# A change to a kernel

A Trainium2 kernel in Tile for eight cores. Each change is traced through the code before it is run; then its result is given, and at the end why.

## The inputs

From the reference program:

~~~python
kernel_name = 'mk_adaln_d1_jaxref_r8_6dfbe1'
~~~

The reference program's inputs, by name, type and shape, before any split over the cores:

~~~text
L0_attn_x: bfloat16 [4, 512, 128]
L0_attn_Wqkv: bfloat16 [384, 128]
L0_attn_bqkv: bfloat16 [384]
L0_attn_gq: bfloat16 [128]
L0_attn_gk: bfloat16 [128]
L0_attn_Wout: bfloat16 [128, 128]
L0_attn_bout: bfloat16 [128]
L0_attn_gout: bfloat16 [128]
L0_ffn_w_router: bfloat16 [8, 128]
L0_ffn_w_gate: bfloat16 [8, 256, 128]
L0_ffn_w_up: bfloat16 [8, 256, 128]
L0_ffn_w_down: bfloat16 [8, 128, 256]
L0_ffn_ln_gamma: bfloat16 [128]
L0_ffn_ln_beta: bfloat16 [128]
L0_c: bfloat16 [4, 128]
L0_wmod: bfloat16 [128, 768]
~~~

## The kernel

This version passes the check below. Lines that stand in the diff are not repeated here, as marked.

~~~python
import numpy as np
import concourse.bass as bass
from concourse import mybir
from concourse.libnrt import (
    PhysicalAddress,
    get_dma_mask_from_physical,
    logical_to_physical_core_id,
)
from concourse.masks import make_identity
F32 = mybir.dt.float32
BF16 = mybir.dt.bfloat16
ACT = mybir.ActivationFunctionType
ALU = mybir.AluOpType
P = 128
GROUPS = [list(range(8))]
NW = (4, 2, 2, 3, 4)
def input_shard_spec():
    return {
        "L0_attn_x": (("core_a", "core_b"), None, None),
        "L0_c": (("core_a", "core_b"), None),
    }
def _const_pack():
    eye = np.eye(P, dtype=np.float32)
    swap = np.roll(eye, 64, axis=1)
    kd_head = (np.arange(P) % 64) // 4
    vd_head = np.arange(P) // 8
    mask = (kd_head[:, None] == vd_head[None, :]).astype(np.float32)
    mask16 = (kd_head[:, None] == np.arange(16)[None, :]).astype(np.float32)
    return np.concatenate([eye, swap, 0.5 * eye, mask, mask16], axis=1)
def _rope():
    inv = 1.0 / (10000.0 ** (np.arange(0, 8, 2, dtype=np.float32) / 8.0))
    f = np.outer(np.arange(512, dtype=np.float32), inv).astype(np.float32)
# ... lines 33 to 47 stand in the diff
    def as_row(ap):
        return ap.rearrange("(o d) -> o d", o=1)
    def as_col(ap):
        return ap.rearrange("(p o) -> p o", o=1)
    with (
        tc.sbuf_pool(name="sb", bufs=1) as sb,
        tc.sbuf_pool(name="wk", bufs=3) as wk,
# ... lines 55 to 62 stand in the diff
            psml = p1.tile([P, 512], F32, tag="sml", name="psml")
            pdm = p1.tile([P, 512], F32, tag="dm", name="pdm")
            used = [0]
            def small(w, name):
                used[0] += w
                return psml[:, used[0] - w : used[0]]
            xs = t_([P, 4, P], BF16, "xs")
            ccol = t_([P, 1], BF16, "ccol")
            wmod = t_([P, 768], BF16, "wmod")
            wq = t_([P, 3, P], BF16, "wq")
            ident = t_([P, P], BF16, "ident")
            cp = t_([P, 528], BF16, "cp")
            eyeswap, ihalf = cp[:, 0:256], cp[:, 256:384]
            mask, mask16 = cp[:, 384:512], cp[:, 512:528]
            bv = t_([1, P], BF16, "bv")
            cols = t_([P, 4], BF16, "cols")
            gob = t_([P, 2], BF16, "gob")
            bo = t_([1, P], BF16, "bo")
            gbt = t_([P, 2, P], BF16, "gbt")
            wo = t_([P, 2, P], BF16, "wo")
            wr = t_([8, P], BF16, "wr")
            ropek = t_([P, 2, 2, 256], BF16, "ropek")
            ropeq = t_([P, 2, 256], BF16, "ropeq")
            x_o = t_([P, 2, P], BF16, "x_o")
            wgT = t_([P, 1, 2048], BF16, "wgT")
            wuT = t_([P, 1, 2048], BF16, "wuT")
            wdT = t_([P, 2, 1024], BF16, "wdT")
            epsc = t_([P, 5], F32, "epsc")
            V.memset(epsc[:, 0:1], 1e-5)
            zt = t_([P, 512], BF16, "zt")
            V.memset(zt[:], 0.0)
            V.memset(epsc[:, 1:2], 1.1920929e-07)
            V.memset(epsc[:, 2:3], 1.1920929e-07 * 1e-12)
            V.memset(epsc[:, 3:4], float(np.exp(-1.0)))
# ... lines 97 to 135 stand in the diff
            def rsqrt(out, in_, scale, eps):
                n = in_.shape[-1]
                sd = wk.tile([P, 4], F32, name="sd")
                S.activation(sd[:, 0:n], in_, ACT.Sqrt, scale=scale, bias=eps)
                return lambda: V.reciprocal(out, sd[:, 0:n])
            keep_warm(4)
            halfp = T.partition_id() % 2
            keep_warm(NW[0])
            sw = t_([P, 2], F32, "sw")
            sc32 = t_([P, 1], F32, "sc32")
            sc2 = t_([P, 2], BF16, "sc2")
# ... lines 147 to 159 stand in the diff
            xn = t_([P, 4, P], BF16, "xn")
            hT = t_([P, 4, P], BF16, "hT")
            def norm(i):
                V.tensor_scalar(xn[:, i, :], xs[:, i, :], mv[:, i, 0:1], rs[:, i : i + 1], op0=ALU.subtract, op1=ALU.mult)
            for i in (0, 1):
                V.bn_stats(st[:, i, :], xs[:, i, :])
# ... lines 166 to 246 stand in the diff
            sqq = t_([P, 256], BF16, "sqq")
            prod = t_([P, 2, 2, 256], BF16, "prod")
# ... lines 249 to 285 stand in the diff
                G.tensor_scalar(w[1][:, 0:n], ab, 0.5, None, op0=ALU.max)
                G.tensor_tensor(out, w[0][:, 0:n], w[1][:, 0:n], op=ALU.mult)
            gac = t_([P, 3], F32, "gac")
            gates(gac[:, 0:1], ga_, gaa[:], 1)
            G.tensor_tensor(gac[:, 1:2], gac[:, 0:1], gob[:, 0:1], op=ALU.mult)
            G.tensor_tensor(gac[:, 2:3], gac[:, 1:2], gob[:, 1:2], op=ALU.mult)
            gbc = t_([P, 1], BF16, "gbc")
            G.tensor_copy(gbc[:], gac[:, 2:3])
# ... lines 294 to 301 stand in the diff
            pkv = A([P, 129], F32, "pkv")
            for i in range(4):
                T.matmul(pkv[:], lhsT=kf[:, i, :], rhs=v1[:, i, :], start=(i == 0), stop=(i == 3))
            kvm = t_([P, 144], BF16, "kvm")
# ... lines 306 to 343 stand in the diff
            V.reciprocal(rden[:], den[:])
            at = t_([P, 2, P], BF16, "at")
            atT = t_([P, 256], BF16, "atT")
            paT = [A([P, P], BF16, f"paT{i}") for i in range(2)]
            po = [A([P, 256], F32, f"po{i}") for i in range(2)]
            for i in range(2):
                V.tensor_tensor(at[:, i, :].rearrange("p (h e) -> p h e", h=16), pden[:, i, 0:128].rearrange("p (h e) -> p h e", h=16), rden[:, i, :].unsqueeze(2).to_broadcast([P, 16, 8]), op=ALU.mult)
# ... lines 351 to 357 stand in the diff
            V.tensor_copy(atT[:, 128:256], paT[1][:])
            so = t_([P, 2], F32, "so")
            junk = t_([P, P], BF16, "junk")
            rro = t_([P, 2], F32, "rro")
            x2 = t_([P, 2, P], F32, "x2")
            st2 = t_([P, 2, 6], F32, "st2")
            mv2 = t_([P, 2, 2], F32, "mv2")
            rs2 = t_([P, 2], F32, "rs2")
            xh = t_([P, 2, P], BF16, "xh")
            h2T = t_([P, 2, P], BF16, "h2T")
            x2b = t_([P, 2, P], F32, "x2b")
            lg = t_([P, 2, 8], F32, "lg")
            mx = t_([P, 2, 8], F32, "mx")
            sm = t_([P, 2, 1], F32, "sm")
            z = t_([P, 2, 8], F32, "z")
            th = t_([P, 2, 8], F32, "th")
            ge = t_([P, 2, 8], F32, "ge")
            rw = t_([P, 2, 8], BF16, "rw")
            ro = []
            for i in range(2):
                T.matmul(po[i][:], lhsT=atT[:, i * 128 : i * 128 + 128], rhs=woT[:], start=False, stop=True)
            for i in range(2):
# ... lines 380 to 392 stand in the diff
            G.tensor_copy(woR[:, 0, :], rt[:, 1, :])
            G.tensor_tensor(woR[:, 1, :], rt[:, 1, :], woR[:, 0, :], op=ALU.subtract)
            ppr = small(16, "ppr")
            for i in range(2):
                for k in range(2):
                    T.matmul(ppr[:, 8 * i : 8 * i + 8], lhsT=atT[:, i * 128 : i * 128 + 128], rhs=woR[:, k, :], start=(k == 0), stop=(k == 1))
            gbr = t_([P, P], F32, "gbr")
            gates(gbr[:], gr[:], gm[:], P)
            gbg = t_([P, P], F32, "gbg")
# ... lines 402 to 456 stand in the diff
                    T.matmul(prw[:, k, :], lhsT=rw[:, i, 4 * s + k : 4 * s + k + 1].to_broadcast([P, P]), rhs=ihalf, start=True, stop=True)
            def scale(i, s, a, b):
                rwb = wk.tile([P, 4, P], BF16, name="rwb")
                S.activation(rwb[:, a:b, :], prws[i, s][:, a:b, :], ACT.Copy)
                for k in range(a, b, 2):
                    G.tensor_tensor(xsc[:, i, 4 * s + k : 4 * s + k + 2, :], h2T[:, i : i + 1, :].to_broadcast([P, 2, P]), rwb[:, k : k + 2, :], op=ALU.mult)
            def scale_v(i):
                V.tensor_tensor(xsc[:, i, 0:2, :], h2T[:, i : i + 1, :].to_broadcast([P, 2, P]), prws[i, 0][:, 0:2, :], op=ALU.mult)
            def up(u):
                i, q = u // 4, u % 4
                pu_ = A([P, 4, P], F32, "pu_")
                for j in range(4):
                    T.matmul(pu_[:, j, :], lhsT=wuT[:, 0, (4 * q + j) * 128 : (4 * q + j) * 128 + 128], rhs=xsc[:, i, 2 * q + j // 2, :], start=True, stop=True)
                hh = hhs[u] = wk.tile([P, 4, P], BF16, name="hh")
                V.tensor_tensor(hh[:].rearrange("p j c -> p (j c)"), sgs[u][:], pu_[:].rearrange("p j c -> p (j c)"), op=ALU.mult)
            def down(u):
                i, q = u // 4, u % 4
                if q == 0:
                    ys.append(p1.tile([P, P], F32, tag=["dm", "sml"][i], name=f"y{i}"))
                for j in range(4):
                    e, c = 2 * q + j // 2, j % 2
                    T.matmul(ys[i][:], lhsT=hhs[u][:, j, :], rhs=wdT[:, c, e * 128 : e * 128 + 128], start=(q == 0 and j == 0), stop=(q == 3 and j == 3))
# ... lines 479 to 531 stand in the diff
            V.bn_aggr(mvy[:, 1, :], sty[:, 1, :])
# ... lines 533 to 553 stand in the diff
~~~

## The check

Each version is built for the chip and then run in the instruction-level simulator with its race detector on. The run must end, and the outputs must be finite and agree with the reference within bounds. A version can fail by a data race, a semaphore race, a deadlock, NaN or inf, wrong values, a read of memory that it has not written, or a refusal by the build. The simulator fills memory that was never written with NaN and refuses most reads of bytes that still belong to an earlier tile. Tile gives a tile its slot at its first write; tiles of one tag take their slots in the order in which the code first writes them, while other ready work may be reordered; a deadlock over slots is found when the kernel is built. The race detector takes semaphore waits and drains, with what follows from them, as order. Queue order serves between TensorE's matmuls and transposes, except in the row-tile case below; on another engine it does not order a compute instruction's write after an earlier compute instruction's read, whatever the distance. It also counts as data races, when nothing orders them, two engines on one PSUM bank and 32-partition quadrant, reads included; two matmuls from different row tiles of one tiling mode into one bank and quadrant; and two Pool instructions in which different Q7 cores both read or both write the same 16 partitions, the cores being counted from each operand's start partition. A wait on an engine's compute instruction covers its earlier compute instructions. Most reads of SBUF or PSUM bytes last written under another tensor's name are refused, padding included.

## Change 1, to the kernel above

~~~diff
--- before.py
+++ after.py
@@ -33,15 +33,18 @@
     c, s = np.tile(np.cos(f), (1, 32)), np.tile(np.sin(f), (1, 32))
     s[:, 64:] *= -1.0
     t = np.stack([c, s])
-    t = t.reshape(2, 2, P, 2, P).transpose(1, 4, 0, 3, 2)
-    return np.ascontiguousarray(t.reshape(2 * P, 512))
+    k = t.reshape(2, 2, P, 2, P).transpose(1, 4, 0, 3, 2)
+    q = t.reshape(2, 2, 256, P).transpose(1, 3, 0, 2)
+    return np.ascontiguousarray(k.reshape(2 * P, 512)), np.ascontiguousarray(q.reshape(2 * P, 512))
 def kernel(tc, ins, outs):
     import ml_dtypes
     nc = tc.nc
     V, S, T, G, SP = nc.vector, nc.scalar, nc.tensor, nc.gpsimd, nc.sync
     bf = ml_dtypes.bfloat16
     cpack_d = nc.inline_tensor(_const_pack().astype(bf), name="cpack")
-    rope_d = nc.inline_tensor(_rope().astype(bf), name="rope")
+    rope_k, rope_q = _rope()
+    ropek_d = nc.inline_tensor(rope_k.astype(bf), name="rope_k")
+    ropeq_d = nc.inline_tensor(rope_q.astype(bf), name="rope_q")
     x_d, out_d = ins["L0_attn_x"], outs[0]
     wqkv_d = ins["L0_attn_Wqkv"]
     bqkv_d = ins["L0_attn_bqkv"]
@@ -55,8 +58,8 @@
     ):
         def t_(shape, dt, name):
             return sb.tile(shape, dt, name=name)
-        gath = t_([P, 8, 256], BF16, "gath")
-        mine = t_([P, 256], BF16, "mine")
+        gath = [nc.dram_tensor(f"gath{i}", [8, P, P], BF16) for i in range(2)]
+        mine = [t_([P, P], BF16, f"mine{i}") for i in range(2)]
         with tc.manual_schedule(), tc.psum_pool(name="ps", bufs=6) as ps, tc.psum_pool(name="p1", bufs=1) as p1:
             def A(shape, dt, name):
                 return ps.tile(shape, dt, tag="a", name=name)
@@ -97,39 +100,36 @@
             V.memset(epsc[:, 4:5], -0.5)
             eps_ln, eps_rms, eps_q = epsc[:, 0:1], epsc[:, 1:2], epsc[:, 2:3]
             x_v = x_d[0, :, :].rearrange("(h p t) d -> p h t d", h=2, p=P, t=2)
+            warm = t_([P, 3], F32, "warm")
+            S.activation(warm[:, 0:1], eps_ln, ACT.Sqrt)
             with nc.allow_non_contiguous_dma(reason="small vectors"):
-                for h in range(2):
-                    SP.dma_start(xs[:, 2 * h : 2 * h + 2, :], x_v[:, h, :, :])
-                S.dma_start(ccol[:], as_col(ins["L0_c"][0, :]))
-                G.dma_start(wmod[:], ins["L0_wmod"][:, :])
+                G.dma_start(wmod[:, 0:256], ins["L0_wmod"][:, 0:256])
+                SP.dma_start(xs[:, 0:2, :], x_v[:, 0, :, :])
+                SP.dma_start(ccol[:], as_col(ins["L0_c"][0, :]))
+                SP.dma_start(xs[:, 2:4, :], x_v[:, 1, :, :])
                 SP.dma_start(wq[:], wqkv_d[:, :].rearrange("(j c) d -> c j d", j=3))
-                S.dma_start(cols[:, 0:2], bqkv_d[0:256].rearrange("(j p) -> p j", j=2))
-                S.dma_start(cols[:, 2:3], as_col(ins["L0_attn_gq"][:]))
-                S.dma_start(cols[:, 3:4], as_col(ins["L0_attn_gk"][:]))
+                SP.dma_start(cols[:, 0:2], bqkv_d[0:256].rearrange("(j p) -> p j", j=2))
                 SP.dma_start(cp[:], cpack_d[:, :])
-                SP.dma_start(ropek[:].rearrange("p h s t -> p h (s t)"), rope_d[:, :].rearrange("(h p) n -> p h n", h=2))
+                SP.dma_start(ropek[:].rearrange("p h s t -> p h (s t)"), ropek_d[:, :].rearrange("(h p) n -> p h n", h=2))
                 SP.dma_start(bv[:], as_row(bqkv_d[256:384]))
                 half = SP.partition_id() % 2
-                SP.dma_start(ropeq[:], rope_d[bass.ds(half * 128, 128), :].rearrange("p (s c) -> p s c", s=2))
-                SP.dma_start(x_o[:], x_d[0, bass.ds(half * 256, 256), :].rearrange("(p t) d -> p t d", t=2))
+                SP.dma_start(ropeq[:], ropeq_d[bass.ds(half * 128, 128), :].rearrange("p (s c) -> p s c", s=2))
+                SP.dma_start(x_o[:], x_d[0, bass.ds(half * 256, 256), :].rearrange("(t p) d -> p t d", t=2))
                 SP.dma_start(wo[:, 0, :], ins["L0_attn_Wout"][:, :])
                 SP.dma_start_transpose(wgT[:], ins["L0_ffn_w_gate"][:, :, :].rearrange("e f d -> (e f) d"))
                 SP.dma_start_transpose(wuT[:], ins["L0_ffn_w_up"][:, :, :].rearrange("e f d -> (e f) d"))
                 SP.dma_start_transpose(wdT[:], ins["L0_ffn_w_down"][:, :, :].rearrange("e d f -> (e d) f"))
-            warm = t_([P, 3], F32, "warm")
-            S.activation(warm[:, 0:1], eps_ln, ACT.Sqrt)
+                for g in gath:
+                    SP.dma_start(g[:].rearrange("r p d -> (r p d)").rearrange("(p b f) -> p b f", p=P, b=2), zt[:].unsqueeze(1).to_broadcast([P, 2, 512]))
             make_identity(nc, ident[:])
-            onesf = t_([P, P], F32, "onesf")
-            V.memset(onesf[:], 1.0)
-            meanf = t_([P, P], F32, "meanf")
-            V.memset(meanf[:], -1.0 / P)
+            onesb = t_([P, P], BF16, "onesb")
+            V.memset(onesb[:], 1.0)
             ones_row = t_([1, P], BF16, "ones_row")
             V.memset(ones_row[:], 1.0)
             ones_col = t_([P, 1], BF16, "ones_col")
             V.memset(ones_col[:], 1.0)
             v1 = t_([P, 4, 129], BF16, "v1")
             V.memset(v1[:, :, 128:129], 1.0)
-            V.memset(gath[:], 0.0)
             def keep_warm(n, w=512):
                 for _ in range(n):
                     T.matmul(pdm[:, 0:w], lhsT=zt[:, 0:128], rhs=zt[:, 0:w], start=True, stop=True)
@@ -147,13 +147,14 @@
             st = t_([P, 4, 6], F32, "st")
             mv = t_([P, 4, 2], F32, "mv")
             rs = t_([P, 4], F32, "rs")
-            cf = t_([P, 1], F32, "cf")
             with nc.allow_non_contiguous_dma(reason="small vectors"):
+                G.dma_start(cols[:, 2:3], as_col(ins["L0_attn_gq"][:]))
+                G.dma_start(cols[:, 3:4], as_col(ins["L0_attn_gk"][:]))
+                G.tensor_tensor(sw[:, 0:1], epsc[:, 3:4], ccol[:], op=ALU.pow)
+                G.dma_start(wmod[:, 256:768], ins["L0_wmod"][:, 256:768])
+                G.dma_start(wr[:], ins["L0_ffn_w_router"][:, :])
                 G.dma_start(gob[:, 0:1], as_col(ins["L0_attn_gout"][:]))
-                G.tensor_copy(cf[:], ccol[:])
-                G.tensor_tensor(sw[:, 0:1], epsc[:, 3:4], cf[:], op=ALU.pow)
                 G.dma_start(gob[:, 1:2], as_col(ins["L0_attn_bout"][:]))
-                G.dma_start(wr[:], ins["L0_ffn_w_router"][:, :])
                 G.dma_start(bo[:], as_row(ins["L0_attn_bout"][:]))
                 for i, n in enumerate(["L0_ffn_ln_gamma", "L0_ffn_ln_beta"]):
                     G.dma_start(gbt[:, i, :], as_row(ins[n][:]).to_broadcast([P, P]))
@@ -166,81 +167,73 @@
             for i in (0, 1):
                 V.bn_aggr(mv[:, i, :], st[:, i, :])
             r01 = rsqrt(rs[:, 0:2], mv[:, 0:2, 1], 1.0, eps_ln)
-            for i in (2, 3):
-                V.bn_stats(st[:, i, :], xs[:, i, :])
+            V.bn_stats(st[:, 2, :], xs[:, 2, :])
+            V.tensor_scalar(sw[:, 1:2], sw[:, 0:1], 1.0, None, op0=ALU.add)
+            V.bn_stats(st[:, 3, :], xs[:, 3, :])
+            V.reciprocal(sw[:, 1:2], sw[:, 1:2])
             r01()
-            for i in (2, 3):
-                V.bn_aggr(mv[:, i, :], st[:, i, :])
+            V.bn_aggr(mv[:, 2, :], st[:, 2, :])
+            V.tensor_tensor(sc32[:], ccol[:], sw[:, 1:2], op=ALU.mult)
+            V.bn_aggr(mv[:, 3, :], st[:, 3, :])
             r23 = rsqrt(rs[:, 2:4], mv[:, 2:4, 1], 1.0, eps_ln)
+            V.tensor_copy(sc2[:, 0:1], sc32[:])
             norm(0)
-            V.tensor_scalar(sw[:, 1:2], sw[:, 0:1], 1.0, None, op0=ALU.add)
+            V.tensor_tensor(sc2[:, 1:2], sc32[:], sc2[:, 0:1], op=ALU.subtract)
             norm(1)
-            V.reciprocal(sw[:, 1:2], sw[:, 1:2])
             r23()
-            V.tensor_tensor(sc32[:], cf[:], sw[:, 1:2], op=ALU.mult)
             norm(2)
-            V.tensor_copy(sc2[:, 0:1], sc32[:])
             norm(3)
-            V.tensor_tensor(sc2[:, 1:2], sc32[:], sc2[:, 0:1], op=ALU.subtract)
             wT = t_([P, 384], BF16, "wT")
             pw = A([P, 384], F32, "pw")
+            ptr = [A([P, 2, P], BF16, f"ptr{h}") for h in range(2)]
+            def modcol(dst, blk, one=False):
+                for k in range(2):
+                    T.matmul(dst, lhsT=wmod[:, blk * 128 : blk * 128 + 128], rhs=sc2[:, k : k + 1], start=(k == 0), stop=(k == 1 and not one))
+                if one:
+                    T.matmul(dst, lhsT=ones_row[:], rhs=ones_row[0:1, 0:1], start=False, stop=True)
+            def flip(i):
+                T.transpose(ptr[i // 2][:, i % 2, :], xn[:, i, :], ident[:])
             ev, od = ident[:, bass.ds(0, 64, step=2)], ident[:, bass.ds(1, 64, step=2)]
             for j in range(2):
                 for b, m in enumerate([ev, od]):
                     T.matmul(pw[:, j * 128 + b * 64 : j * 128 + b * 64 + 64], lhsT=wq[:, j, :], rhs=m, start=True, stop=True)
             T.matmul(pw[:, 256:384], lhsT=wq[:, 2, :], rhs=ident[:], start=True, stop=True)
-            ptr = [A([P, 2, P], BF16, f"ptr{h}") for h in range(2)]
+            pm = small(5, "pm")
+            modcol(pm[:, 0:1], 0)
+            modcol(pm[:, 1:2], 1, True)
+            for i in range(4):
+                flip(i)
+            mcol = t_([P, 5], F32, "mcol")
+            S.activation(wT[:], pw[:], ACT.Copy)
+            S.activation(mcol[:, 0:2], pm[:, 0:2], ACT.Copy)
+            sa, ca1, sb_, cb1, ga_ = (mcol[:, i : i + 1] for i in range(5))
             pc = small(4, "pc")
             T.matmul(pc[0:64, 0:4], lhsT=ev, rhs=cols[:], start=True, stop=True)
             T.matmul(pc[64:128, 0:4], lhsT=od, rhs=cols[:], start=True, stop=True)
-            pwr = small(8, "pwr")
-            T.matmul(pwr[:, 0:8], lhsT=wr[:], rhs=ident[0:8, 0:8], start=True, stop=True)
-            S.activation(wT[:], pw[:], ACT.Copy)
+            S.activation(hT[:, 0:2, :], ptr[0][:], ACT.Identity, bias=sa, scale=ca1)
+            V.tensor_scalar(hT[:, 2:4, :], ptr[1][:], ca1, sa, op0=ALU.mult, op1=ALU.add)
             qc = t_([P, 4], F32, "qc")
             S.activation(qc[:], pc[:, 0:4], ACT.Copy)
             bq_, bk_, gq_, gk_ = (qc[:, i : i + 1] for i in range(4))
-            wrs = t_([P, 8], F32, "wrs")
-            S.activation(wrs[:], pwr[:, 0:8], ACT.Copy)
             Dk = t_([P, 2, P], BF16, "Dk")
             Dq = t_([P, 2, P], BF16, "Dq")
             Df = lambda D: D[:].rearrange("p s c -> p (s c)")
-            def flip(i):
-                T.transpose(ptr[i // 2][:, i % 2, :], xn[:, i, :], ident[:])
-            flip(0)
-            flip(1)
-            flip(2)
-            flip(3)
-            pm = small(5, "pm")
-            for j, blk in enumerate([0, 1, 3, 4, 2]):
-                for k in range(2):
-                    T.matmul(pm[:, j : j + 1], lhsT=wmod[:, blk * 128 : blk * 128 + 128], rhs=sc2[:, k : k + 1], start=(k == 0), stop=(k == 1))
-            pg = A([P, P], F32, "pg")
-            for k in range(2):
-                T.matmul(pg[:], lhsT=sc2[:, k : k + 1].to_broadcast([P, P]), rhs=wmod[:, 640:768], start=(k == 0), stop=(k == 1))
-            mcol = t_([P, 5], F32, "mcol")
-            mc1 = t_([P, 5], F32, "mc1")
-            S.activation(mcol[:], pm[:, 0:5], ACT.Copy)
-            S.activation(mc1[:], pm[:, 0:5], ACT.Identity, bias=onesf[:, 0:1])
-            gaa = t_([P, 1], F32, "gaa")
-            S.activation(gaa[:], pm[:, 4:5], ACT.Abs, scale=2.0)
-            sa, ca1, sb_, cb1, ga_ = mcol[:, 0:1], mc1[:, 1:2], mcol[:, 2:3], mc1[:, 3:4], mcol[:, 4:5]
-            S.activation(hT[:, 0:2, :], ptr[0][:], ACT.Identity, bias=sa, scale=ca1)
-            V.tensor_scalar(hT[:, 2:4, :], ptr[1][:], ca1, sa, op0=ALU.mult, op1=ALU.add)
             V.tensor_scalar(Df(Dk), eyeswap, gk_, None, op0=ALU.mult)
+            V.tensor_scalar(Df(Dq), eyeswap, gq_, None, op0=ALU.mult)
             pk = [A([P, 256], F32, f"pk{h}") for h in range(2)]
             pvv = A([P, 4, P], F32, "pvv")
             T.matmul(pvv[:], lhsT=ones_row[:], rhs=bv[:].unsqueeze(1).to_broadcast([1, 4, P]), start=True, stop=False)
-            gr = t_([P, P], F32, "gr")
-            gm = t_([P, P], F32, "gm")
-            S.activation(gr[:], pg[:], ACT.Copy)
-            S.activation(gm[:], pg[:], ACT.Abs, scale=2.0)
             hTf = hT[:].rearrange("p i c -> p (i c)")
             for h in range(2):
                 T.matmul(pk[h][:], lhsT=wT[:, 128:256], rhs=hTf[:, h * 256 : h * 256 + 256], start=True, stop=True)
             pq = A([P, 256], F32, "pq")
-            T.matmul(pq[:], lhsT=wT[:, 0:128], rhs=hTf[:, bass.ds(halfp * 256, 256)], start=True, stop=True)
+            T.matmul(pq[:], lhsT=wT[:, 0:128], rhs=hTf[:, bass.ds(halfp * 256, 256)].rearrange("p (b t a) -> p t a b", b=2, t=2), start=True, stop=True)
             for i in range(4):
                 T.matmul(pvv[:, i, :], lhsT=hT[:, i, :], rhs=wT[:, 256:384], start=False, stop=(i == 3))
+            for j, blk in enumerate([3, 4, 2]):
+                modcol(pm[:, 2 + j : 3 + j], blk, j == 1)
+            pwr = small(8, "pwr")
+            T.matmul(pwr[:, 0:8], lhsT=wr[:], rhs=ident[0:8, 0:8], start=True, stop=True)
             ke = t_([P, 2, 256], BF16, "ke")
             qe = t_([P, 256], BF16, "qe")
             sqk = t_([P, 2, 256], BF16, "sqk")
@@ -249,37 +242,47 @@
             prodq = t_([P, 2, 256], BF16, "prodq")
             kf = t_([P, 4, P], BF16, "kf")
             rk = t_([P, 4], F32, "rk")
+            gaa = t_([P, 1], F32, "gaa")
+            wrs = t_([P, 8], F32, "wrs")
+            gr = t_([P, P], F32, "gr")
+            gm = t_([P, P], F32, "gm")
             S.activation(ke[:, 0, :], pk[0][:], ACT.Identity, bias=bk_)
             V.tensor_scalar(ke[:, 1, :], pk[1][:], bk_, None, op0=ALU.add)
             for h in range(2):
                 S.activation(sqk[:, h, :], ke[:, h, :], ACT.Square)
+            S.activation(mcol[:, 2:5], pm[:, 2:5], ACT.Copy)
+            S.activation(gaa[:], pm[:, 4:5], ACT.Abs, scale=2.0)
+            S.activation(wrs[:], pwr[:, 0:8], ACT.Copy)
             for h in range(2):
                 V.tensor_tensor(prod[:, h, :, :], ke[:, h : h + 1, :].to_broadcast([P, 2, 256]), ropek[:, h, :, :], op=ALU.mult)
             V.tensor_scalar(qe[:], pq[:], bq_, None, op0=ALU.add)
-            V.tensor_scalar(Df(Dq), eyeswap, gq_, None, op0=ALU.mult)
             V.tensor_tensor(prodq[:], qe[:].unsqueeze(1).to_broadcast([P, 2, 256]), ropeq[:], op=ALU.mult)
             kr = [A([P, 2, P], F32, f"kr{h}") for h in range(2)]
             pssk = small(4, "pssk")
-            rks = []
-            for h in range(2):
+            def rotate(h):
                 for t in range(2):
                     for s in range(2):
                         T.matmul(kr[h][:, t, :], lhsT=prod[:, h, s, t * 128 : t * 128 + 128], rhs=Dk[:, s, :], start=(s == 0), stop=(s == 1))
-                for t in range(2):
-                    T.matmul(pssk[:, 2 * h + t : 2 * h + t + 1], lhsT=sqk[:, h, t * 128 : t * 128 + 128], rhs=ones_col[:], start=True, stop=True)
-                rks.append(rsqrt(rk[:, 2 * h : 2 * h + 2], pssk[:, 2 * h : 2 * h + 2], 1.0 / 128, eps_rms))
-                S.activation(v1[:, 2 * h : 2 * h + 2, 0:128], pvv[:, 2 * h : 2 * h + 2, :], ACT.Copy)
+            rotate(0)
+            for i in range(4):
+                T.matmul(pssk[:, i : i + 1], lhsT=sqk[:, i // 2, (i % 2) * 128 : (i % 2) * 128 + 128], rhs=ones_col[:], start=True, stop=True)
+            rotate(1)
+            S.activation(v1[:, 0:2, 0:128], pvv[:, 0:2, :], ACT.Copy)
+            rks = rsqrt(rk[:], pssk[:, 0:4], 1.0 / 128, eps_rms)
+            S.activation(v1[:, 2:4, 0:128], pvv[:, 2:4, :], ACT.Copy)
+            pg = A([P, P], F32, "pg")
+            for k in range(2):
+                T.matmul(pg[:], lhsT=sc2[:, k : k + 1].to_broadcast([P, P]), rhs=wmod[:, 640:768], start=(k == 0), stop=(k == 1))
             pqr = A([P, 256], F32, "pqr")
             for s in range(2):
                 T.matmul(pqr[:], lhsT=Dq[:, s, :], rhs=prodq[:, s, :], start=(s == 0), stop=(s == 1))
-            rks[0]()
-            V.tensor_scalar(kf[:, 0, :], kr[0][:, 0, :], 0.0, rk[:, 0:1], op0=ALU.max, op1=ALU.mult)
-            rks[1]()
-            S.activation(kf[:, 1, :], kr[0][:, 1, :], ACT.Relu, scale=rk[:, 1:2])
-            V.tensor_scalar(kf[:, 2, :], kr[1][:, 0, :], 0.0, rk[:, 2:3], op0=ALU.max, op1=ALU.mult)
-            S.activation(kf[:, 3, :], kr[1][:, 1, :], ACT.Relu, scale=rk[:, 3:4])
+            rks()
+            for i in range(1, 4):
+                V.tensor_scalar(kf[:, i, :], kr[i // 2][:, i % 2, :], 0.0, rk[:, i : i + 1], op0=ALU.max, op1=ALU.mult)
+            S.activation(kf[:, 0, :], kr[0][:, 0, :], ACT.Relu, scale=rk[:, 0:1])
+            V.tensor_tensor(sqq[:], qe[:], qe[:], op=ALU.mult)
             qfT = t_([P, 256], BF16, "qfT")
-            V.tensor_scalar(qfT[:], pqr[:], 0.0, None, op0=ALU.max)
+            S.activation(qfT[:], pqr[:], ACT.Relu)
             def gates(out, g, ab, n):
                 w = [wk.tile([P, P], F32, name=f"gw{k}") for k in range(2)]
                 G.tensor_scalar(w[0][:, 0:n], g, 0.0, -0.5, op0=ALU.is_ge, op1=ALU.add)
@@ -294,8 +297,11 @@
             wrf = t_([P, 2, 8], F32, "wrf")
             G.tensor_scalar(wrf[:, 0, :], wrs[:], cb1, None, op0=ALU.mult)
             G.tensor_scalar(wrf[:, 1, :], wrs[:], sb_, None, op0=ALU.mult)
+            wfh = t_([P, 2, 16], BF16, "wfh")
+            wff = wrf[:].rearrange("p a b -> p (a b)")
+            G.tensor_copy(wfh[:, 0, :], wff)
+            G.tensor_tensor(wfh[:, 1, :], wff, wfh[:, 0, :], op=ALU.subtract)
             G.tensor_scalar(wo[:, 1, :], wo[:, 0, :], gac[:, 1:2], None, op0=ALU.mult)
-            G.tensor_tensor(sqq[:], qe[:], qe[:], op=ALU.mult)
             pxo = A([P, 256], BF16, "pxo")
             for i in range(2):
                 T.transpose(pxo[:, i * 128 : i * 128 + 128], x_o[:, i, :], ident[:])
@@ -306,38 +312,42 @@
             V.tensor_scalar(kvm[:, 128:144], mask16, pkv[:, 128:129], None, op0=ALU.mult)
             V.tensor_tensor(kvm[:, 0:128], pkv[:, 0:128], mask, op=ALU.mult)
             pwo = A([P, 256], F32, "pwo")
-            for b in range(2):
-                T.matmul(pwo[:, b * 128 : b * 128 + 128], lhsT=wo[:, b, :], rhs=ident[:], start=True, stop=True)
+            T.matmul(pwo[:, 0:128], lhsT=wo[:, 0, :], rhs=ident[:], start=True, stop=True)
             pss = small(2, "pss")
             for i in range(2):
                 T.matmul(pss[:, i : i + 1], lhsT=sqq[:, i * 128 : i * 128 + 128], rhs=ones_col[:], start=True, stop=True)
-            pct = small(16, "pct")
-            T.matmul(pct[:, 0:8], lhsT=meanf[:], rhs=wrf[:, 0, :], start=True, stop=True)
-            T.matmul(pct[:, 8:16], lhsT=onesf[:], rhs=wrf[:, 1, :], start=True, stop=True)
+            eq = t_([P, 2], F32, "eq")
+            S.activation(eq[:], pss[:, 0:2], ACT.Sqrt, scale=1e-12 / 128, bias=eps_q)
+            xoT = t_([P, 256], BF16, "xoT")
+            S.activation(xoT[:], pxo[:], ACT.Copy)
+            gr = t_([P, P], F32, "gr")
+            gm = t_([P, P], F32, "gm")
+            S.activation(gr[:], pg[:], ACT.Copy)
+            S.activation(gm[:], pg[:], ACT.Abs, scale=2.0)
+            keep_warm(NW[1], 128)
+            pden = A([P, 2, 144], F32, "pden")
+            for i in range(2):
+                T.matmul(pden[:, i, :], lhsT=qfT[:, i * 128 : i * 128 + 128], rhs=kvm[:], start=True, stop=True)
+            T.matmul(pwo[:, 128:256], lhsT=wo[:, 1, :], rhs=ident[:], start=True, stop=True)
             pbo = small(128, "pbo")
             T.matmul(pbo[0:1, :], lhsT=gbc[:], rhs=ident[:], start=True, stop=True)
-            eq = t_([P, 2], F32, "eq")
-            S.activation(eq[:], pss[:, 0:2], ACT.Sqrt, scale=1e-12 / 128, bias=eps_q)
-            cc1 = t_([P, 2, 8], F32, "cc1")
-            S.activation(cc1[:].rearrange("p a b -> p (a b)"), pct[:, 0:16], ACT.Copy)
+            pct = small(16, "pct")
+            for k in range(2):
+                T.matmul(pct[:, 0:16], lhsT=onesb[:], rhs=wfh[:, k, :], start=(k == 0), stop=(k == 1))
             bor = t_([1, P], BF16, "bor")
             S.activation(bor[:], pbo[0:1, :], ACT.Copy)
             woT = t_([P, 256], BF16, "woT")
             S.activation(woT[:], pwo[:], ACT.Copy)
-            xoT = t_([P, 256], BF16, "xoT")
-            S.activation(xoT[:], pxo[:], ACT.Copy)
-            keep_warm(NW[1], 256)
-            pden = A([P, 2, 144], F32, "pden")
-            for i in range(2):
-                T.matmul(pden[:, i, :], lhsT=qfT[:, i * 128 : i * 128 + 128], rhs=kvm[:], start=True, stop=True)
+            cc1 = t_([P, 2, 8], F32, "cc1")
+            S.activation(cc1[:, 0, :], pct[:, 0:8], ACT.Copy, scale=-1.0 / 128)
+            S.activation(cc1[:, 1, :], pct[:, 8:16], ACT.Copy)
             wrc = t_([P, 3, 8], F32, "wrc")
             G.tensor_tensor(wrc[:, 0, :], cc1[:, 0, :], wrf[:, 0, :], op=ALU.add)
-            G.tensor_scalar(wrc[:, 1, :], wrc[:, 0, :], gac[:, 1:2], None, op0=ALU.mult)
-            G.tensor_scalar(wrc[:, 2, :], wrc[:, 0, :], gac[:, 2:3], None, op0=ALU.mult)
-            wrh = t_([P, 2, 8], BF16, "wrh")
-            wrl = t_([P, 2, 8], BF16, "wrl")
-            G.tensor_copy(wrh[:], wrc[:, 0:2, :])
-            G.tensor_tensor(wrl[:], wrc[:, 0:2, :], wrh[:], op=ALU.subtract)
+            G.tensor_tensor(wrc[:, 1:3, :], wrc[:, 0:1, :].to_broadcast([P, 2, 8]), gac[:, 1:3].unsqueeze(2).to_broadcast([P, 2, 8]), op=ALU.mult)
+            wrh = t_([P, 3, 8], BF16, "wrh")
+            wrl = t_([P, 3, 8], BF16, "wrl")
+            G.tensor_copy(wrh[:], wrc[:])
+            G.tensor_tensor(wrl[:], wrc[:], wrh[:], op=ALU.subtract)
             den = t_([P, 2, 16], F32, "den")
             V.tensor_tensor(den[:], pden[:, :, 128:144], eq[:].unsqueeze(2).to_broadcast([P, 2, 16]), op=ALU.add)
             rden = t_([P, 2, 16], F32, "rden")
@@ -351,7 +361,7 @@
             for i in range(2):
                 T.matmul(po[i][:, 0:128], lhsT=ones_row[:], rhs=bo[:], start=True, stop=False)
                 T.matmul(po[i][:, 128:256], lhsT=ones_row[:], rhs=bor[:], start=False, stop=False)
-            keep_warm(NW[2], 256)
+            keep_warm(NW[2], 128)
             for i in range(2):
                 T.transpose(paT[i][:], at[:, i, :], ident[:])
             S.activation(atT[:, 0:128], paT[0][:], ACT.Copy)
@@ -380,13 +390,14 @@
                 S.activation(junk[:], po[i][:, 0:128], ACT.Square, accum_out=so[:, i : i + 1])
                 ro.append(rsqrt(rro[:, i : i + 1], so[:, i : i + 1], 1.0 / 128, eps_rms))
             pc2 = small(32, "pc2")
-            T.matmul(pc2[:, 0:8], lhsT=onesf[:], rhs=wrc[:, 2, :], start=True, stop=True)
+            T.matmul(pc2[:, 0:8], lhsT=onesb[:], rhs=wrh[:, 2, :], start=True, stop=False)
+            T.matmul(pc2[:, 0:8], lhsT=onesb[:], rhs=wrl[:, 2, :], start=False, stop=True)
             T.matmul(pc2[:, 8:16], lhsT=wo[:, 0, :], rhs=wrh[:, 1, :], start=True, stop=False)
             T.matmul(pc2[:, 8:16], lhsT=wo[:, 0, :], rhs=wrl[:, 1, :], start=False, stop=True)
             for i in range(2):
                 T.matmul(pc2[:, 16 + 8 * i : 24 + 8 * i], lhsT=xoT[:, i * 128 : i * 128 + 128], rhs=wrh[:, 0, :], start=True, stop=False)
                 T.matmul(pc2[:, 16 + 8 * i : 24 + 8 * i], lhsT=xoT[:, i * 128 : i * 128 + 128], rhs=wrl[:, 0, :], start=False, stop=True)
-            keep_warm(NW[3], 512)
+            keep_warm(NW[3], 128)
             rt = t_([P, 4, 8], F32, "rt")
             S.activation(rt[:].rearrange("p a b -> p (a b)"), pc2, ACT.Copy)
             woR = t_([P, 2, 8], BF16, "woR")
@@ -402,55 +413,67 @@
             G.tensor_tensor(gbg[:], gbr[:], gbt[:, 0, :], op=ALU.mult)
             gbb = t_([P, P], F32, "gbb")
             G.tensor_tensor(gbb[:], gbr[:], gbt[:, 1, :], op=ALU.mult)
-            keep_warm(NW[4], 512)
-            r2 = []
+            keep_warm(NW[4], 128)
             def resid(i):
                 V.scalar_tensor_tensor(x2[:, i, :], po[i][:, 128:256], rro[:, i : i + 1], x_o[:, i, :], op0=ALU.mult, op1=ALU.add)
             def normed(i):
                 V.tensor_scalar(xh[:, i, :], x2[:, i, :], mv2[:, i, 0:1], rs2[:, i : i + 1], op0=ALU.subtract, op1=ALU.mult)
+            def logit_a(i):
+                V.scalar_tensor_tensor(lg[:, i, :], lg[:, i, :], rro[:, i : i + 1], rt[:, 2 + i, :], op0=ALU.mult, op1=ALU.add)
+            def logit_b(i):
+                V.scalar_tensor_tensor(lg[:, i, :], lg[:, i, :], rs2[:, i : i + 1], cc1[:, 1, :], op0=ALU.mult, op1=ALU.add)
+            def modulated(i):
+                V.tensor_scalar(h2T[:, i, :], ptr2[i][:], cb1, sb_, op0=ALU.mult, op1=ALU.add)
+            def middle(i):
+                V.tensor_scalar(sm[:, i, :], mx[:, i, 0:1], mx[:, i, 1:2], -0.5, op0=ALU.add, op1=ALU.mult)
+                V.tensor_scalar(ge[:, i, :], lg[:, i, :], mx[:, i, 1:2], None, op0=ALU.is_ge)
+            def tanh(i):
+                S.activation(th[:, i, :], lg[:, i, :], ACT.Tanh, bias=sm[:, i, :])
+            def weight(i):
+                V.scalar_tensor_tensor(rw[:, i, :], th[:, i, :], 1.0, ge[:, i, :], op0=ALU.add, op1=ALU.mult)
             ro[0]()
             resid(0)
             ro[1]()
             V.bn_stats(st2[:, 0, :], x2[:, 0, :])
+            V.tensor_tensor(lg[:], ppr[:, 0:16].rearrange("p (i e) -> p i e", i=2), rt[:, 0:1, :].to_broadcast([P, 2, 8]), op=ALU.add)
+            V.bn_aggr(mv2[:, 0, :], st2[:, 0, :])
+            r20 = rsqrt(rs2[:, 0:1], mv2[:, 0, 1:2], 1.0, eps_ln)
+            S.activation(warm[:, 1:2], mv2[:, 0, 1:2], ACT.Silu)
             resid(1)
-            V.bn_aggr(mv2[:, 0, :], st2[:, 0, :])
-            r2.append(rsqrt(rs2[:, 0:1], mv2[:, 0, 1:2], 1.0, eps_ln))
+            logit_a(0)
+            r20()
             V.bn_stats(st2[:, 1, :], x2[:, 1, :])
-            V.tensor_tensor(lg[:], ppr[:, 0:16].rearrange("p (i e) -> p i e", i=2), rt[:, 0:1, :].to_broadcast([P, 2, 8]), op=ALU.add)
+            normed(0)
+            logit_b(0)
+            ptr2 = [A([P, P], BF16, f"ptr2{i}") for i in range(2)]
+            T.transpose(ptr2[0][:], xh[:, 0, :], ident[:])
             V.bn_aggr(mv2[:, 1, :], st2[:, 1, :])
-            r2.append(rsqrt(rs2[:, 1:2], mv2[:, 1, 1:2], 1.0, eps_ln))
-            S.activation(warm[:, 1:2], mv2[:, 1, 1:2], ACT.Silu)
-            r2[0]()
-            V.scalar_tensor_tensor(lg[:, 0, :], lg[:, 0, :], rro[:, 0:1], rt[:, 2, :], op0=ALU.mult, op1=ALU.add)
-            normed(0)
-            r2[1]()
-            V.scalar_tensor_tensor(lg[:, 1, :], lg[:, 1, :], rro[:, 1:2], rt[:, 3, :], op0=ALU.mult, op1=ALU.add)
+            ve = t_([P, 1], F32, "ve")
+            G.tensor_scalar(ve[:], mv2[:, 1, 1:2], 1e-5, None, op0=ALU.add)
+            G.tensor_tensor(rs2[:, 1:2], ve[:], epsc[:, 4:5], op=ALU.pow)
+            V.max(mx[:, 0, :], lg[:, 0, :])
+            modulated(0)
+            middle(0)
+            tanh(0)
+            logit_a(1)
+            weight(0)
             normed(1)
-            ptr2 = [A([P, P], BF16, f"ptr2{i}") for i in range(2)]
-            for i in range(2):
-                T.transpose(ptr2[i][:], xh[:, i, :], ident[:])
-            V.scalar_tensor_tensor(lg[:, 0, :], lg[:, 0, :], rs2[:, 0:1], cc1[:, 1, :], op0=ALU.mult, op1=ALU.add)
-            V.tensor_scalar(h2T[:, 0, :], ptr2[0][:], cb1, sb_, op0=ALU.mult, op1=ALU.add)
-            V.scalar_tensor_tensor(lg[:, 1, :], lg[:, 1, :], rs2[:, 1:2], cc1[:, 1, :], op0=ALU.mult, op1=ALU.add)
-            V.max(mx[:, 0, :], lg[:, 0, :])
-            V.tensor_scalar(h2T[:, 1, :], ptr2[1][:], cb1, sb_, op0=ALU.mult, op1=ALU.add)
-            V.max(mx[:, 1, :], lg[:, 1, :])
-            G.tensor_copy(gath[:, 0, 0:16], x2[:, 0, 0:16])
+            logit_b(1)
+            T.transpose(ptr2[1][:], xh[:, 1, :], ident[:])
             for i in range(2):
                 G.tensor_tensor(x2b[:, i, :], x2[:, i, :], gbb[:], op=ALU.add)
-            V.tensor_tensor(sm[:], mx[:, :, 0:1], mx[:, :, 1:2], op=ALU.add)
-            V.tensor_tensor(ge[:], lg[:], mx[:, :, 1:2].to_broadcast([P, 2, 8]), op=ALU.is_ge)
-            V.scalar_tensor_tensor(z[:], lg[:], 2.0, sm[:].to_broadcast([P, 2, 8]), op0=ALU.mult, op1=ALU.subtract)
             ys = []
             xsc = t_([P, 2, 8, P], BF16, "xsc")
             sgs, prws, hhs = {}, {}, {}
+            pgs, pus = {}, {}
             def gate(u):
                 i, q = u // 4, u % 4
-                pg_ = A([P, 4, P], F32, "pg_")
+                pgs[u] = A([P, 4, P], F32, "pg_")
                 for j in range(4):
-                    T.matmul(pg_[:, j, :], lhsT=wgT[:, 0, (4 * q + j) * 128 : (4 * q + j) * 128 + 128], rhs=h2T[:, i, :], start=True, stop=True)
-                sg = sgs[u] = t_([P, 512], BF16, f"sg{u}")
-                S.activation(sg[:], pg_[:], ACT.Silu)
+                    T.matmul(pgs[u][:, j, :], lhsT=wgT[:, 0, (4 * q + j) * 128 : (4 * q + j) * 128 + 128], rhs=h2T[:, i, :], start=True, stop=True)
+            def silu(u):
+                sgs[u] = t_([P, 512], BF16, f"sg{u}")
+                S.activation(sgs[u][:], pgs[u][:], ACT.Silu)
             def spread(i, s):
                 prw = prws[i, s] = A([P, 4, P], F32, "prw")
                 for k in range(4):
@@ -479,53 +502,60 @@
             sty = t_([P, 2, 6], F32, "sty")
             mvy = t_([P, 2, 2], F32, "mvy")
             yg = t_([P, 2, P], F32, "yg")
-            yf = t_([P, P], F32, "yf")
             sdy = t_([P, 2], F32, "sdy")
             rry = t_([P, 2], F32, "rry")
             nmy = t_([P, 1], F32, "nmy")
-            gate(0)
-            gate(1)
-            S.activation(th[:], z[:], ACT.Tanh, scale=0.5)
-            V.scalar_tensor_tensor(rw[:], th[:], 1.0, ge[:], op0=ALU.add, op1=ALU.mult)
+            for u in range(4):
+                gate(u)
+            silu(0)
             spread(0, 0)
             scale_v(0)
+            V.max(mx[:, 1, :], lg[:, 1, :])
+            modulated(1)
+            middle(1)
+            spread(0, 1)
             scale(0, 0, 2, 4)
-            gate(2)
-            spread(0, 1)
+            silu(1)
             scale(0, 1, 0, 4)
-            gate(3)
             up(0)
             gate(4)
+            silu(2)
+            tanh(1)
+            weight(1)
+            silu(3)
             up(1)
-            down(0)
             spread(1, 0)
             scale(1, 0, 0, 4)
+            down(0)
             up(2)
+            gate(5)
+            silu(4)
+            up(3)
+            spread(1, 1)
+            silu(5)
+            scale(1, 1, 0, 4)
             down(1)
-            gate(5)
-            spread(1, 1)
-            scale(1, 1, 0, 4)
-            up(3)
+            gate(6)
+            silu(6)
+            up(4)
             down(2)
-            gate(6)
-            up(4)
+            up(5)
+            gate(7)
+            silu(7)
+            S.activation(warm[:, 2:3], sgs[7][:, 0:1], ACT.Sqrt, scale=0.0, bias=eps_ln)
             down(3)
-            S.activation(yf[:], ys[0][:], ACT.Copy)
-            gate(7)
-            up(5)
-            V.bn_stats(sty[:, 0, :], yf[:])
+            up(6)
+            V.bn_stats(sty[:, 0, :], ys[0][:])
             V.bn_aggr(mvy[:, 0, :], sty[:, 0, :])
             G.tensor_scalar(sdy[:, 0:1], mvy[:, 0, 1:2], 1e-5, None, op0=ALU.add)
             G.tensor_tensor(rry[:, 0:1], sdy[:, 0:1], epsc[:, 4:5], op=ALU.pow)
             G.tensor_scalar(nmy[:], mvy[:, 0, 0:1], rry[:, 0:1], -1.0, op0=ALU.mult, op1=ALU.mult)
-            S.activation(warm[:, 2:3], sgs[7][:, 0:1], ACT.Sqrt, scale=0.0, bias=eps_ln)
-            S.activation(yg[:, 0, :], yf[:], ACT.Identity, scale=rry[:, 0:1], bias=nmy[:])
+            S.activation(yg[:, 0, :], ys[0][:], ACT.Identity, scale=rry[:, 0:1], bias=nmy[:])
             G.tensor_tensor(yg[:, 0, :], yg[:, 0, :], gbg[:], op=ALU.mult)
-            G.tensor_tensor(mine[:, 0:128], yg[:, 0, :], x2b[:, 0, :], op=ALU.add)
+            G.tensor_tensor(mine[0][:], yg[:, 0, :], x2b[:, 0, :], op=ALU.add)
             down(4)
-            up(6)
+            up(7)
             down(5)
-            up(7)
             down(6)
             down(7)
             V.bn_stats(sty[:, 1, :], ys[1][:])
@@ -533,21 +563,24 @@
             S.activation(sdy[:, 1:2], mvy[:, 1, 1:2], ACT.Sqrt, bias=eps_ln)
             V.scalar_tensor_tensor(yg[:, 1, :], ys[1][:], mvy[:, 1, 0:1], gbg[:], op0=ALU.subtract, op1=ALU.mult)
             V.reciprocal(rry[:, 1:2], sdy[:, 1:2])
-            V.scalar_tensor_tensor(mine[:, 128:256], yg[:, 1, :], rry[:, 1:2], x2b[:, 1, :], op0=ALU.mult, op1=ALU.add)
-        with tc.collective(replica_groups=GROUPS, shared_outs=[gath[:]], sems=1) as cc:
-            (recv,) = cc.sems
+            V.scalar_tensor_tensor(mine[1][:], yg[:, 1, :], rry[:, 1:2], x2b[:, 1, :], op0=ALU.mult, op1=ALU.add)
+        with tc.collective(replica_groups=GROUPS, shared_outs=[g[:] for g in gath], sems=2) as cc:
             for arm in tc.SwitchCoreId([mybir.EngineType.Pool], n=512):
                 rank = arm.logical % 8
                 base = arm.logical - rank
                 phys = [logical_to_physical_core_id(base + r, arm.node_id_4, trn_type="TRN2") for r in range(8)]
                 me = phys[rank]
                 if rank == 0:
-                    cc.wait_entry_barrier(synchronizes=[gath[:]])
+                    cc.wait_entry_barrier(synchronizes=[g[:] for g in gath])
                     total = sum(bin(get_dma_mask_from_physical(p, me)).count("1") for p in phys[1:])
-                    cc.wait_inc(recv, total, acquire=[gath[:]])
+                    for i in range(2):
+                        cc.wait_inc(cc.sems[i], total, acquire=[gath[i][:]])
                 else:
                     pa = PhysicalAddress.from_phys(phys[0])
-                    cc.remote_dma(gath[:, rank, :], mine[:], remote_sem=recv, pid=pa.pnc, routing_id=pa.rid, dma_engine_mask=get_dma_mask_from_physical(me, phys[0]))
-        o_v = out_d[:, :, :].rearrange("b (h p t) d -> p (b h) (t d)", h=2, p=P, t=2)
-        SP.dma_start(o_v[:, 0, :], mine[:])
-        SP.dma_start(o_v[:, 1:8, :], gath[:, 1:8, :])
+                    for i in range(2):
+                        cc.remote_dma(gath[i][rank], mine[i][:], remote_sem=cc.sems[i], pid=pa.pnc, routing_id=pa.rid, dma_engine_mask=get_dma_mask_from_physical(me, phys[0]))
+        o_v = out_d[:, :, :].rearrange("b (h t p) d -> t (b h) p d", h=2, p=P, t=2)
+        for i in range(2):
+            SP.dma_start(o_v[i, 0], mine[i][:])
+        for i in range(2):
+            SP.dma_start(o_v[i, 1:8], gath[i][1:8])
~~~

### Trace

1. The hunks, in order.
- `_rope` returns two tables, and `ropek_d` and `ropeq_d` are inlined.
- `gath` becomes two DRAM tensors [8,128,128]; `mine` becomes two [128,128] tiles.
- Loads are reordered, `wmod` is loaded in two pieces, `x_o` becomes token-major, and SP zero-fills `gath`. `onesf`/`meanf` become `onesb`.
- `cf` is dropped. `modcol` adds the 1 by matmul, and `mc1` goes.
- Attention, the `pct`/`pc2` sums, the residual and the router are reordered per half.
- Gates are hoisted ahead of `silu`, the `pg_`/`prw`/`pu_` rotation changes, and `yf` goes.
- The collective uses two semaphores and two remote DMAs, and the output view changes.

2. Does the query token order still agree? `xs` column 2h+t, partition p, holds token 256h+2p+t. Within a half, column c = 128b+64t+a has parity b and p = 64t+a, hence token 2(64t+a)+b = 128t+2a+b. `rearrange("p (b t a) -> p t a b", b=2, t=2)` emits position 128t+2a+b. So `pq` column n is token n of the half. `t.reshape(2, 2, 256, P).transpose(1, 3, 0, 2)` gives (half, feature, cos/sin, token), the same order. `x_o` with `"(t p) d -> p t d"` and output `"b (h t p) d -> t (b h) p d"` agree with it: tile i, row p is token 128i+p. b and h merge, as 2×256 rows is one batch. The moving operand has three free dims (2,64,2), which fits a 4-D pattern, and 256 elements match `pq`.

3. Modulation columns. `modcol(pm[:, 0:1], 0)` and `modcol(pm[:, 1:2], 1, True)` run two and three matmuls, the third adding `ones_row` times 1. The later loop puts blocks 3, 4, 2 in columns 2, 3, 4, with the 1 added at j=1. `sa, ca1, sb_, cb1, ga_` then mean what they meant. Each `start=True` clears the bits of the whole bank on the quadrants it writes; the Trainium skill's PSUM page states that a group already open there would lose its sum. Each group in `psml` here ends before the next begins on TensorE, so nothing open is cleared. `small` widths visible: 5+4+8+4+2+128+16+32+16 = 215, below 512.

4. New operands and their writers. `ccol` (bf16) enters `pow` and a multiply with fp32 partners; the SP load writes it. `cols[:, 2:4]` and `wmod[:, 256:768]` come by Pool DMAs before the matmuls in code, and their readers wait by data dependence. `onesb` is memset. `wfh` holds `wrf` as high and low bf16 parts, both summed into `pct`; `scale=-1.0 / 128` replaces `meanf`. `wrh`/`wrl` have three rows, and row 2 feeds `pc2[:, 0:8]`. `gac[:, 1:3]` is written before `wrc[:, 1:3, :]` reads it.

5. Question: do the two `gr`/`gm` tiles under one tag in a `bufs=1` pool block each other? The first pair has no access at all, so it never has a first write and never takes a slot. `S.activation(gr[:], pg[:], ACT.Copy)` writes the second pair, and `gates(gbr[:], gr[:], gm[:], P)` names the second. `z` is likewise unused now.

6. Tag `a`, six slots, front part. First writes: `pw`, `ptr0`, `ptr1`, `pvv`, `pk0`, `pk1`; then `pq` needs `pw` (read by `wT` earlier), `kr0` needs `ptr0`, `kr1` needs `ptr1` (both read by `hT`). For `pg`, `pk0` and `pk1` are read by `ke`; both `v1` copies, which read `pvv`, stand above it too. For `pqr` and `pxo`, `pk1` is read by `ke` and `pq` by `qe`. For `pkv`, `pvv` is read by the `v1` copies; for `pwo` and `pden`, `kr0` and `kr1` are both read by `kf`. For `po0`, `pg` is read by `gr`/`gm` before `pden`. For `po1`, `paT0` and `paT1`, `pqr` (`qfT`), `pxo` (`xoT`) and `pkv` (`kvm`) are read above. No later reader is needed.

7. Tag `a`, back part. `ptr20` takes `pwo` and `ptr21` `pden`, both read. `pg_0..3` take `po0`, `po1`, `paT0`, `paT1`; the last `po` read is `resid(1)`. `prw00` takes `ptr20`, after `modulated(0)`. `prw01` takes `ptr21`: `modulated(1)` stands above `spread(0, 1)`. `pu0` takes pg0 (`silu(0)`), pg4 takes pg1 (`silu(1)`), `pu1` pg2 (`silu(2)`), `prw10` pg3 (`silu(3)` above `spread(1, 0)`). `pu2`, pg5, `pu3` take `prw00`, `prw01`, `pu0`, all consumed; `prw11` takes pg4, with `silu(4)` above. pg6 takes `pu1`. The tail consumes every tile before its successor.

8. `hh`, three slots: `up(u)` needs `down(u-3)` above it. `up(3)`: `down(0)` is above. `up(4)`: `down(1)`. `up(5)`: `down(2)`. `up(6)`: `down(3)`. `up(7)`: `down(4)`. It holds throughout. `sd` closes likewise, each reciprocal following within at most two more tiles. `y0` takes `dm` after the last `keep_warm`, and `y1` takes `sml` after `lg` has read `ppr`.

9. Router per half. `sm` = -(m0+m1)/2 and tanh(lg+sm) equals the old tanh(0.5(2lg-m0-m1)). `weight(0)` precedes `spread(0, 0)`; `weight(1)` precedes `spread(1, 0)`. `rs2[:, 1:2]` is (var+1e-5)^-0.5 from Pool, written before `normed(1)`. `tanh(1)` follows `middle(1)` in code.

10. Could two engines meet in one bank? VectorE `scale_v` and ScalarE `scale` both read `prw00`; `bn_stats` and the Identity activation both read `y0`. Both pairs lie within one tile, where Tile serialises two engines on one bank.

11. The collective. Each `gath[i]` has 131072 elements; `(p b f)` with p=128, b=2 gives f=512, equal to `zt` broadcast [128,2,512]. No byte is left unwritten. Can a peer write before the zero-fill lands? The collective's entry barrier, opened with `shared_outs=[g[:] for g in gath]`, orders them. Each semaphore counts one DMA per peer, and `total` sums seven masks, so the waits on `cc.sems[0]` and `cc.sems[1]` are separate. The removed `G.tensor_copy(gath[:, 0, 0:16], ...)` wrote a row nobody printed reads. Output sizes are [128,128] for rank 0 and [7,128,128] for the rest.

12. Remote DMA into HBM exists per the Trainium skill's hang page; how this builder resolves the peer's DRAM address is not printed. Transposes are queued above the zero-fill, and Tile serialises transposes with remote sends.

13. Weighing: no ordering, slot or value fault was found. The riskiest new access is the remote write into DRAM `gath`, closed by the entry barrier and `acquire=[gath[i][:]]`; the remaining doubt is a builder refusal there or a value slip. The forecast is that the version passes.

Verdict before the run: it passes the check (chance of passing: 76 in 100).

### Result

The version passed the check.

## Why change 1 passed

A near version produced NaN or inf:

~~~text
concourse.bass_interp.WorkerFailure: Worker process crashed during simulation: 8 (exit code 1)
Worker 8 raised bass_rust.NonfiniteError: gath has 114688 nan elements, 100%
~~~

From that version to this one (the hunks that bear on the fault; 2 others are left out):

~~~diff
--- before.py
+++ after.py
@@ -120,4 +120,6 @@
                 SP.dma_start_transpose(wuT[:], ins["L0_ffn_w_up"][:, :, :].rearrange("e f d -> (e f) d"))
                 SP.dma_start_transpose(wdT[:], ins["L0_ffn_w_down"][:, :, :].rearrange("e d f -> (e d) f"))
+                for g in gath:
+                    SP.dma_start(g[:].rearrange("r p d -> (r p d)").rearrange("(p b f) -> p b f", p=P, b=2), zt[:].unsqueeze(1).to_broadcast([P, 2, 512]))
             make_identity(nc, ident[:])
             onesb = t_([P, P], BF16, "onesb")
@@ -459,5 +461,4 @@
             logit_b(1)
             T.transpose(ptr2[1][:], xh[:, 1, :], ident[:])
-            SP.dma_start(gath[0, 0, 0:1, 0:8], xh[0:1, 0, 0:8])
             for i in range(2):
                 G.tensor_tensor(x2b[:, i, :], x2[:, i, :], gbb[:], op=ALU.add)
@@ -571,15 +572,15 @@
                 me = phys[rank]
                 if rank == 0:
-                    cc.wait_entry_barrier(synchronizes=[gath[:]])
+                    cc.wait_entry_barrier(synchronizes=[g[:] for g in gath])
                     total = sum(bin(get_dma_mask_from_physical(p, me)).count("1") for p in phys[1:])
                     for i in range(2):
-                        cc.wait_inc(cc.sems[i], total, acquire=[gath[i, 1:8]])
+                        cc.wait_inc(cc.sems[i], total, acquire=[gath[i][:]])
                 else:
                     pa = PhysicalAddress.from_phys(phys[0])
                     for i in range(2):
-                        cc.remote_dma(gath[i, rank], mine[i][:], remote_sem=cc.sems[i], pid=pa.pnc, routing_id=pa.rid, dma_engine_mask=get_dma_mask_from_physical(me, phys[0]))
+                        cc.remote_dma(gath[i][rank], mine[i][:], remote_sem=cc.sems[i], pid=pa.pnc, routing_id=pa.rid, dma_engine_mask=get_dma_mask_from_physical(me, phys[0]))
         o_v = out_d[:, :, :].rearrange("b (h t p) d -> t (b h) p d", h=2, p=P, t=2)
         for i in range(2):
             SP.dma_start(o_v[i, 0], mine[i][:])
         for i in range(2):
-            SP.dma_start(o_v[i, 1:8], gath[i, 1:8])
+            SP.dma_start(o_v[i, 1:8], gath[i][1:8])
~~~

Every core, not only rank 0, ends with `SP.dma_start(o_v[i, 1:8], gath[i][1:8])`, but peers send only to `phys[0]`. On ranks 1 to 7 nothing arrives in `gath`, so their only printed writer is the new loop `for g in gath: SP.dma_start(g[:]..., zt[:].unsqueeze(1).to_broadcast([P, 2, 512]))`. It covers 128·2·512 = 131072 elements, all of one `gath[i]`. It replaces the removed `V.memset(gath[:], 0.0)`, which protected the SBUF `gath` before.

The near version had no fill. Its only printed local write was `SP.dma_start(gath[0, 0, 0:1, 0:8], xh[0:1, 0, 0:8])`, 8 elements of row 0, outside the slice that is read. The message counts 114688 NaN elements, 100%, and 7·128·128 = 114688 is exactly one `gath[i, 1:8]`. The message does not give the worker's rank, but on rank 0 the read waits, through `acquire=`, until the peers' rows have landed, so a slice that is all NaN belongs to a sending rank. `cc.wait_inc` stands in the rank 0 arm only; on the other ranks the join of the arms pads the count up to rank 0's total, so their read goes ahead although no data comes.

The deciding rule comes from the checker: memory never written holds NaN. On rank 0 the fill must not overwrite arrivals, and the collective's entry barrier, opened with `shared_outs=[g[:] for g in gath]`, orders it before the sends.

On a chip. No chip run of this version is shown, and a pass in the simulator leaves that open.

The trace in hindsight. The forecast was right. Step 11 decided it: 131072 elements filled, "No byte is left unwritten". It never said that ranks 1 to 7 receive nothing and yet read rows 1 to 7, so step 13 named the remote write and the entry barrier as the riskiest place, while the near version's failure lies in the fill. Step 12 left the peer's DRAM address to unprinted builder code; the pass settles that the builder and simulator accept remote writes into DRAM `gath`. Step 5's question over the duplicate `gr` and `gm` tiles is settled too, as is the slot count of steps 6 and 7, since the build found no deadlock.

To carry over. When a gather buffer moves to DRAM and its memset goes, list for each rank who writes the slice that rank reads. Ranks that only send and still read the buffer need a local fill that covers at least that slice.
